# A change to a kernel

A Trainium2 kernel in raw Bass. Each change is traced through the code before it is run; then its result is given, and at the end why.

## The inputs

From the reference program:

~~~python
kernel_name = 'mk_xattn_ffn_d1_seqx_r8_c1fb85'
~~~

The reference program's inputs, by name, type and shape:

~~~text
x: float32 [32, 64, 128]
ctx_768: float32 [32, 64, 96]
L0_xattn_Wq: float32 [128, 128]
L0_xattn_Wk: float32 [128, 96]
L0_xattn_Wv: float32 [128, 96]
L0_xattn_Wo: float32 [128, 128]
L0_ffn_Wr: float32 [128, 8]
L0_ffn_W1: float32 [8, 128, 512]
L0_ffn_b1: float32 [8, 512]
L0_ffn_W2: float32 [8, 512, 128]
L0_ffn_b2: float32 [8, 128]
~~~

## The kernel

This version passes the check below. Parts that the changes do not touch are left out, as marked.

~~~python
import numpy as np
from contextlib import ExitStack
import concourse.bass as bass
from concourse import mybir
from concourse.alu_op_type import AluOpType as ALU
B, S, D = 32, 64, 128
KV = 96
H = 16
DK = D // H
E, F = 8, 512
P = 128
TOK = B * S
TILES = TOK // P
GROUPS = 4
GB = B // GROUPS
GT = TILES // GROUPS
GC = TOK // GROUPS
HP = H // 2
C = HP // 2
VC = 2 * DK + 2
FC = F // P
RW = D + 4
MEAN, VAR, RSTD, TOP = D, D + 1, D + 2, D + 3
SLOTS = TILES
CODES = E * SLOTS
JOBS = TILES + E - 1
JC = JOBS + 1
EARLY = TILES - 4
EPS = 1e-5
NOWHERE = 4095
def build(nc, a):
    f32, f16, i32, u32 = mybir.dt.float32, mybir.dt.float16, mybir.dt.int32, mybir.dt.uint32
    ACT, AX = mybir.ActivationFunctionType, mybir.AxisListType
    ds = bass.ds
    ctx = ExitStack()
    with ctx:
        def sb(name, shape, dt=f32):
            return ctx.enter_context(nc.sbuf_tensor(name, shape, dt))
        def sem(name):
            return ctx.enter_context(nc.semaphore(name))
        ident = sb("ident", [P, P])
        parity = sb("parity", [P, 2])
        wq, wo = sb("wq", [D, D]), sb("wo", [D, D])
        wk, wv = sb("wk", [KV, D]), sb("wv", [KV, D])
        wr = sb("wr", [D, E])
        ctx_t = sb("ctx_t", [KV, TOK])
        rows = sb("rows", [P, TILES, RW])
        stats = sb("stats", [P, TILES, 6])
        moments = sb("moments", [P, TILES, 2])
        rstd1 = sb("rstd1", [P, TILES])
        zero = sb("zero", [P, 1])
        neg_half, eps = sb("neg_half", [P, TILES]), sb("eps", [P, TILES])
        q_t = sb("q_t", [D, TOK])
        k_t = sb("k_t", [D, TOK])
        k_diag = sb("k_diag", [D, HP, TOK])
        v_diag = sb("v_diag", [P, B, C, 2, VC])
# ... lines 57 to 60 left out
        xn = work[:, :].rearrange("p (t d) -> p t d", t=TILES)
# ... lines 62 to 70 left out
        xn2 = sb("xn2", [P, D])
        xn2_t = sb("xn2_t", [D, P])
        top = sb("top", [P, 1])
        logit = sb("logit", [P, TILES, E])
        gexp = sb("gexp", [P, E])
        gsum = sb("gsum", [P, TILES])
        tri = sb("tri", [P, P], f16)
        ones = sb("ones", [P, P], f16)
        first = sb("first", [P, E])
        token1 = sb("token1", [P, TILES])
        count_up = sb("count_up", [P, P])
        position = sb("position", [P, P], f16)
        code_row = sb("code_row", [P, CODES], f16)
        partition = sb("partition", [P, 1])
        cand = sb("cand", [P, TILES, E])
        best = sb("best", [P, TILES])
        onehot = sb("onehot", [P, TILES, E], f16)
# ... lines 88 to 107 left out
        w1 = sb("w1", [D, E * F])
        w2 = sb("w2", [P, E * FC * D])
        b1 = sb("b1", [P, E * F])
        b2 = sb("b2", [P, E * D])
        NG, NR, NI = 6, 3, 3
# ... lines 113 to 120 left out
        res = sb("res", [P, NR, D])
        bank = [ctx.enter_context(nc.psum_tensor(f"bank{i}", [P, 512], f32)) for i in range(8)]
        x_mid = nc.dram_tensor("x_mid", [TOK, RW], f32, kind="Internal").ap()
        wk_in, w_in, ctx_in, const_in, ffn_in = sem("wk_in"), sem("w_in"), sem("ctx_in"), sem("const_in"), sem("ffn_in")
        x_in = [sem(f"x_in{g}") for g in range(GROUPS)]
        zero_set, filled = sem("zero_set"), sem("filled")
        zeroed = [sem(f"zeroed{g}") for g in range(GROUPS)]
        v_fixed = sem("v_fixed")
        stats_done, moments_done, rstd1_in, rstd1_done, xn_done = (
            sem("stats_done"), sem("moments_done"), sem("rstd1_in"), sem("rstd1_done"), sem("xn_done"))
        k_done, v_done, xt_done, q_done = sem("k_done"), sem("v_done"), sem("xt_done"), sem("q_done")
        k_out, v_out0, v_out1, xt_out, q_out = (
            sem("k_out"), sem("v_out0"), sem("v_out1"), sem("xt_out"), sem("q_out"))
        k_diag_in = sem("k_diag_in")
        v_now_done = sem("v_now_done")
        q_par_done, s_done, max_done, sub_done = sem("q_par_done"), sem("s_done"), sem("max_done"), sem("sub_done")
        st_done, exp_done, pv_done = sem("st_done"), sem("exp_done"), sem("pv_done")
        den_done, o_done, ot_done, ot_out, proj_done = (
            sem("den_done"), sem("o_done"), sem("ot_done"), sem("ot_out"), sem("proj_done"))
        xm_done, stats2_done, moments2_done, vare_done, rstd2_done, xn2_done = (
            sem("xm_done"), sem("stats2_done"), sem("moments2_done"), sem("vare_done"),
            sem("rstd2_done"), sem("xn2_done"))
        x2t_done, x2t_out, route_done, top_done, logit_done, gsum_done, row_done = (
            sem("x2t_done"), sem("x2t_out"), sem("route_done"), sem("top_done"),
            sem("logit_done"), sem("gsum_done"), sem("row_done"))
# ... lines 146 to 157 left out
        def after(eng, s, n):
            if not (isinstance(n, int) and n <= 0):
                eng.wait_ge(s, n)
# ... lines 161 to 167 left out
        def valid(i, n):
            return not isinstance(i, int) or 0 <= i < n
        def has_job(q, n):
            return not isinstance(q, int) or 0 <= n < JOBS
        FIRST = NR + 2
        AHEAD = 4
        def all_jobs(eng, do_job, at_start):
            at_start(0, 0)
            for n in range(FIRST):
                do_job(0, n)
            turns = (JOBS - FIRST - AHEAD) // NG
            with eng.Fori(0, turns) as q:
                at_start(q, FIRST)
                for n in range(FIRST, FIRST + NG):
                    do_job(q, n)
            at_start(0, FIRST + turns * NG)
            for n in range(FIRST + turns * NG, JOBS):
                do_job(0, n)
        def at(i, n):
            return isinstance(i, int) and i == n
        CONSTS = ((parity, "parity"), (tri, "tri"), (first, "first"), (token1, "token1"), (count_up, "count_up"),
                  (position, "position"), (code_row, "code_row"), (partition, "partition"))
        LAG_XM, LAG_ROUTE, LAG_ROW = 3, 4, 5
        PEEL, ATT_END = LAG_ROW, TILES + LAG_ROW
        def place_v(g, m, half, par):
            n = g * GB + m
            dst = v_diag[half * S:(half + 1) * S, n:n + GB - 1:2, :, par, half * DK:(half + 1) * DK]
            src = bank[3 + g % 2][m * S:(m + 1) * S, :].rearrange("p (t c m h d) -> p t c m h d", t=GT, m=2, h=2, d=DK)[:, :, :, half, par, :]
            return dst, src
        block = ctx.enter_context(nc.Block())
        @block.sync
        def _(sp):
            sp.dma_start(wk[:, :], a["wk"]).then_inc(wk_in, 16)
            sp.dma_start(ctx_t[:, :], a["ctx_t"]).then_inc(ctx_in, 16)
            xr = a["x"].rearrange("p (t d) -> p t d", d=D)
            for g in range(GROUPS):
                sp.dma_start(rows[:, g * GT:(g + 1) * GT, 0:D], xr[:, g * GT:(g + 1) * GT, :]).then_inc(x_in[g], 16)
            for dst, name in ((wv, "wv"), (wq, "wq"), (ident, "ident"), (wo, "wo"), (wr, "wr")):
                sp.dma_start(dst[:, :], a[name]).then_inc(w_in, 16)
            for dst, name in CONSTS:
                sp.dma_start(dst[:, :], a[name]).then_inc(const_in, 16)
            for g in range(GROUPS):
                sp.wait_ge(k_out, g + 1)
                sp.wait_ge(zeroed[g], 1)
                for hp in range(HP):
                    r = slice(hp * 2 * DK, (hp + 1) * 2 * DK)
                    c = slice(g * GC, (g + 1) * GC)
                    sp.dma_start(k_diag[r, hp, c], k_t[r, c]).then_inc(k_diag_in, 16)
            sp.dma_start(b1[:, :], a["b1"].partition_broadcast(P)).then_inc(ffn_in, 16)
            sp.dma_start(b2[:, :], a["b2"].partition_broadcast(P)).then_inc(ffn_in, 16)
            sp.dma_start(w1[:, :], a["w1"]).then_inc(ffn_in, 16)
            sp.dma_start(w2[:, :], a["w2"]).then_inc(ffn_in, 16)
            mid = x_mid.rearrange("(t p) w -> p t w", p=P)
            with sp.Fori(0, TILES) as t:
                sp.wait_ge(row_kept, t + 1)
                sp.wait_ge(row_done, t + 1)
                sp.dma_start(mid[:, ds(t, 1), :], rows[:, ds(t, 1), :]).then_inc(rows_out, 16)
        @block.tensor
        def _(pe):
            mm = nc.tensor.matmul
            def project_q(g):
                pe.wait_ge(xt_out, g + 1)
                after(pe, q_out, g - 1)
                mm(bank[6 + g % 2][:, :], wq[:, :], q_t[:, g * GC:(g + 1) * GC], start=True, stop=True).then_inc(q_done, 1)
            k_banks = (0, 1, 2, 5)
            pe.wait_ge(wk_in, 16)
            pe.wait_ge(ctx_in, 16)
            for g in range(GROUPS):
                mm(bank[k_banks[g]][:, :], wk[:, :], ctx_t[:, g * GC:(g + 1) * GC], start=True, stop=True).then_inc(k_done, 1)
            pe.wait_ge(w_in, 5 * 16)
            for g in range(GROUPS):
                after(pe, v_out0, 4 * (g - 1))
                after(pe, v_out1, 4 * (g - 1))
                for i in range(GT):
                    t = g * GT + i
                    last = mm(bank[3 + g % 2][:, i * D:(i + 1) * D], ctx_t[:, t * P:(t + 1) * P], wv[:, :], start=True, stop=True)
                last.then_inc(v_done, 1)
            for g in range(GROUPS):
                pe.wait_ge(xn_done, (g + 1) * GT)
                pe.wait_ge(k_out, g + 1)
                for i in range(GT):
                    last = nc.tensor.transpose(bank[k_banks[g]][:, i * P:(i + 1) * P], xn[:, g * GT + i, :], ident[:, :])
                last.then_inc(xt_done, 1)
                if g:
                    project_q(g - 1)
            project_q(GROUPS - 1)
            pe.wait_ge(k_diag_in, GROUPS * HP * 16)
            pe.wait_ge(v_fixed, 1)
            pe.wait_ge(q_out, GROUPS)
            pe.wait_ge(v_out0, 4 * GROUPS)
            pe.wait_ge(v_out1, 4 * GROUPS)
            def half_step(p, j):
                b = 2 * p + j
# ... lines 261 to 270 left out
                if valid(b - 2, B):
# ... lines 272 to 276 left out
                    for c in range(C):
                        for m in range(2):
                            n = 2 * c + m
                            last = mm(bank[4][j * S:(j + 1) * S, n * VC:(n + 1) * VC], p_t[:, j, n * S:(n + 1) * S],
                                      v_now[:, c, m, :] if j else v_diag[:, ds(b - 2, 1), c, m, :], start=True, stop=True)
                    last.then_inc(pv_done, 1)
            def iteration(p):
                half_step(p, 0)
                if valid(p - 2, TILES):
                    pe.wait_ge(o_done, p - 1)
                    after(pe, ot_out, p - 2)
                    nc.tensor.transpose(bank[6][:, 0:P], o_sb[:, :], ident[:, :]).then_inc(ot_done, 1)
                if valid(p - LAG_ROUTE, TILES):
                    pe.wait_ge(x2t_out, p - LAG_ROUTE + 1)
                    mm(bank[5][:, P:P + E], xn2_t[:, :], wr[:, :], start=True, stop=True).then_inc(route_done, 1)
                half_step(p, 1)
                if valid(p - 2, TILES):
                    pe.wait_ge(ot_out, p - 1)
                    after(pe, xm_done, p - 2)
                    mm(bank[7][:, 0:D], o_t[:, :], wo[:, :], start=True, stop=True).then_inc(proj_done, 1)
                if valid(p - LAG_XM, TILES):
                    pe.wait_ge(xn2_done, p - LAG_XM + 1)
                    after(pe, logit_done, p - LAG_XM)
                    nc.tensor.transpose(bank[5][:, 0:P], xn2[:, :], ident[:, :]).then_inc(x2t_done, 1)
                if at(p, TILES + 1):
                    count(0, EARLY)
                if at(p, TILES + 2):
                    mark(0, EARLY)
            def count(t0, t1):
                pe.wait_ge(onehot_done, 1 if t0 == 0 else 2)
                out = bank[0][:, 0:(TILES + 1) * E].rearrange("p (t e) -> p t e", e=E)
# ... lines 308 to 329 left out
            def expert_of(j):
                return pe.value_load(job_i[0:1, ds(j, 1)], min_val=0, max_val=E - 1)
            def transpose_x(q, n):
                j, k = q * NG + n, n % 2
                pe.wait_ge(xf_done, j + 1)
                after(pe, xft_out, j - 1)
                nc.tensor.transpose(bank[6 + k][:, 0:P], xf[:, k, :], ident[:, :]).then_inc(xft_done, 1)
# ... lines 337 to 348 left out
            def down(q, n):
# ... lines 350 to 353 left out
                for c in range(FC):
                    last = mm(bank[4 + k][:, 0:D], hid_t[:, k, c * P:(c + 1) * P], w2[:, ds(e * (FC * D) + c * D, D)],
                              start=c == 0, stop=c == FC - 1)
                last.then_inc(y_done, 1)
            expert = {}
            def load_experts(q, n):
                for m in (n - 1, n):
                    if has_job(q, m):
                        expert[m] = expert_of(q * NG + m)
            def do_job(q, n):
                up(q, n)
                if has_job(q, n - 1):
                    down(q, n - 1)
                if has_job(q, n + 2):
                    transpose_x(q, n + 2)
                if n not in LAST and has_job(q, n + 1):
                    expert[n + 1] = expert_of(q * NG + n + 1)
                transpose_h(q, n)
            LAST = (FIRST - 1, FIRST + NG - 1)
            transpose_x(0, 0)
            transpose_x(0, 1)
            all_jobs(pe, do_job, load_experts)
            down(0, JOBS - 1)
        @block.scalar
        def _(act):
            go = nc.scalar.activation
            act.wait_ge(zero_set, 1)
            go(k_diag[:, :, 0:GC], zero[:, 0:1].unsqueeze(2).to_broadcast([P, HP, GC]), ACT.Copy).then_inc(zeroed[0], 1)
            k_banks = (0, 1, 2, 5)
            for g in range(GROUPS):
                act.wait_ge(k_done, g + 1)
                go(k_t[:, g * GC:(g + 1) * GC], bank[k_banks[g]][:, :], ACT.Copy).then_inc(k_out, 1)
            for g in range(GROUPS):
                act.wait_ge(v_done, g + 1)
                for half in range(2):
                    for par in range(2):
                        go(*place_v(g, 1, half, par), ACT.Copy).then_inc(v_out1, 1)
            def move_q(g):
                act.wait_ge(q_done, g + 1)
                go(q_t[:, g * GC:(g + 1) * GC], bank[6 + g % 2][:, :], ACT.Copy).then_inc(q_out, 1)
            for g in range(GROUPS):
# ... lines 395 to 403 left out
            def iteration(p):
                if valid(2 * p - 1, B):
                    exps(2 * p - 1, 1)
                if valid(p - 2, TILES):
                    act.wait_ge(ot_done, p - 1)
                    after(act, proj_done, p - 2)
                    go(o_t[:, :], bank[6][:, 0:P], ACT.Copy).then_inc(ot_out, 1)
                if valid(2 * p, B):
                    exps(2 * p, 0)
                if valid(p - LAG_XM, TILES):
                    act.wait_ge(x2t_done, p - LAG_XM + 1)
                    after(act, route_done, p - LAG_XM)
                    go(xn2_t[:, :], bank[5][:, 0:P], ACT.Copy).then_inc(x2t_out, 1)
                if valid(p - LAG_ROUTE, TILES):
                    t = p - LAG_ROUTE
                    after(act, gsum_done, t)
                    act.wait_ge(logit_done, t + 1)
                    go(gexp[:, :], logit[:, ds(t, 1), :].rearrange("p a e -> p (a e)"), ACT.Exp,
                       accum_out=gsum[:, ds(t, 1)]).then_inc(gsum_done, 1)
            pipeline(act, iteration, PEEL, TILES, ATT_END)
            def move_x(q, n):
                j, k = q * NG + n, n % 2
                act.wait_ge(xft_done, j + 1)
                after(act, h_done, j - 1)
                go(xf_t[:, k, :], bank[6 + k][:, 0:P], ACT.Copy).then_inc(xft_out, 1)
# ... lines 429 to 433 left out
            def do_job(q, n):
                if has_job(q, n + 2):
                    move_x(q, n + 2)
                gelu(q, n)
            act.wait_ge(table_done, 1)
            go(table[:, :], bank[1][0:CODES, 0:P], ACT.Copy).then_inc(table_out, 1)
            move_x(0, 0)
            move_x(0, 1)
            all_jobs(act, do_job, lambda q, n: None)
        @block.vector
        def _(dve):
            v = nc.vector
            v.memset(k_diag[:, :, GC:2 * GC], 0.0).then_inc(zeroed[1], 1)
            for g in range(GROUPS):
                dve.wait_ge(x_in[g], 16)
                for t in range(g * GT, (g + 1) * GT):
                    v.bn_stats(stats[:, t, :], rows[:, t, 0:D]).then_inc(stats_done, 1)
            dve.wait_ge(stats_done, TILES)
            for t in range(TILES):
                v.bn_aggr(moments[:, t, :], stats[:, t, :]).then_inc(moments_done, 1)
            def move_v(g):
                dve.wait_ge(v_done, g + 1)
                for half in range(2):
                    for par in range(2):
                        v.tensor_copy(*place_v(g, 0, half, par)).then_inc(v_out0, 1)
            move_v(0)
            move_v(1)
            dve.wait_ge(rstd1_done, 1)
            for t in range(TILES):
                v.tensor_scalar(xn[:, t, :], rows[:, t, 0:D], moments[:, t, 0:1], rstd1[:, t:t + 1],
                                ALU.subtract, ALU.mult).then_inc(xn_done, 1)
            move_v(2)
            move_v(3)
            weighted = bank[4][:, 0:2 * C * VC].rearrange("p (n w) -> p n w", w=VC)
            def largest(b, j):
                dve.wait_ge(s_done, b + 1)
                v.reduce_max(s_max[:, j, :], bank[j][:, :].rearrange("p (h k) -> p h k", h=HP), AX.X).then_inc(max_done, 1)
            def shift(b, j):
                dve.wait_ge(max_done, b + 1)
                after(dve, st_done, b - 1)
                v.tensor_tensor(s_sub[:, j, :].rearrange("p (h k) -> p h k", h=HP), bank[j][:, :].rearrange("p (h k) -> p h k", h=HP),
                                s_max[:, j, :].unsqueeze(2).to_broadcast([P, HP, S]), ALU.subtract).then_inc(sub_done, 1)
            def iteration(p):
                o, m, r, w = p - 2, p - LAG_XM, p - LAG_ROUTE, p - LAG_ROW
                if valid(o, TILES):
                    dve.wait_ge(pv_done, 2 * (o + 1))
                    v.reciprocal(den[:, :, :], weighted[:, :, 2 * DK:VC]).then_inc(den_done, 1)
                if valid(m, TILES):
                    dve.wait_ge(proj_done, m + 1)
                    after(dve, row_kept, m)
                    v.tensor_tensor(row[:, 0:D], bank[7][:, 0:D], rows[:, ds(m, 1), 0:D].rearrange("p a d -> p (a d)"), ALU.add).then_inc(xm_done, 1)
                if valid(o, TILES):
                    dve.wait_ge(den_done, o + 1)
                    after(dve, ot_done, o)
                    v.tensor_tensor(o_sb[:, :].rearrange("p (n m d) -> p n m d", n=2 * C, m=2),
                                    weighted[:, :, 0:2 * DK].rearrange("p n (m d) -> p n m d", m=2),
                                    den[:, :, :].unsqueeze(3).to_broadcast([P, 2 * C, 2, DK]), ALU.mult).then_inc(o_done, 1)
                if valid(2 * p, B):
                    largest(2 * p, 0)
                if valid(m, TILES):
                    dve.wait_ge(xm_done, m + 1)
                    v.bn_stats(stats2[:, :], row[:, 0:D]).then_inc(stats2_done, 1)
                if valid(2 * p, B):
                    shift(2 * p, 0)
                if valid(m, TILES):
                    dve.wait_ge(stats2_done, m + 1)
                    dve.sem_inc(dve_met, 1)
                    v.bn_aggr(row[:, MEAN:VAR + 1], stats2[:, :]).then_inc(moments2_done, 1)
                if at(p, TILES):
                    choose(0, EARLY)
                if valid(w, TILES):
                    dve.wait_ge(gsum_done, w + 1)
                    v.reciprocal(rows[:, ds(w, 1), TOP:RW].rearrange("p a d -> p (a d)"), gsum[:, ds(w, 1)]).then_inc(row_done, 1)
                if valid(r, TILES):
                    dve.wait_ge(route_done, r + 1)
                    v.reduce_max(top[:, :], bank[5][:, P:P + E], AX.X).then_inc(top_done, 1)
                if valid(2 * p + 1, B):
                    largest(2 * p + 1, 1)
                if valid(r, TILES):
                    dve.wait_ge(top_done, r + 1)
                    v.tensor_scalar(logit[:, ds(r, 1), :].rearrange("p a e -> p (a e)"), bank[5][:, P:P + E],
                                    top[:, :], None, ALU.subtract).then_inc(logit_done, 1)
                if valid(2 * p + 1, B):
                    shift(2 * p + 1, 1)
                if at(p, TILES + 1):
                    locate(0, EARLY)
                if at(p, TILES + 2):
                    place(0, EARLY)
            steps = [0]
            def then(ins):
                steps[0] += 1
                ins.then_inc(step, 1)
                dve.wait_ge(step, steps[0])
            def choose(t0, t1):
                n = t1 - t0
                dve.wait_ge(logit_done, t1)
                if t0 == 0:
                    dve.wait_ge(const_in, len(CONSTS) * 16)
                t = slice(t0, t1)
                then(v.scalar_tensor_tensor(cand[:, t, :], logit[:, t, :], 0.0, first[:, :].unsqueeze(1).to_broadcast([P, n, E]),
                                            ALU.is_ge, ALU.mult))
                then(v.reduce_max(best[:, t], cand[:, t, :], AX.X))
                v.tensor_tensor(onehot[:, t, :], cand[:, t, :], best[:, t].unsqueeze(2).to_broadcast([P, n, E]), ALU.is_equal).then_inc(onehot_done, 1)
            def locate(t0, t1):
                n, t = t1 - t0, slice(t0, t1)
# ... lines 539 to 573 left out
            def expert_of(j):
                return dve.value_load(job_i[0:1, ds(j, 1)], min_val=0, max_val=E - 1)
            def norm_x(q, n):
                j, k, g = q * NG + n, n % 2, n % NG
                dve.wait_ge(got[g], (q + n // NG + 1) * 16)
                after(dve, xft_done, j - 1)
                v.tensor_scalar(xf[:, k, :], gathered[:, g, 0:D], gathered[:, g, MEAN:MEAN + 1],
                                gathered[:, g, RSTD:RSTD + 1], ALU.subtract, ALU.mult).then_inc(xf_done, 1)
# ... lines 582 to 586 left out
            def finish(q, n):
                j, k, g, r = q * NG + n, n % 2, n % NG, n % NR
                dve.wait_ge(y_done, j + 1)
                v.tensor_tensor(yb[:, k, :], bank[4 + k][:, 0:D], b2[:, ds(expert[n] * D, D)], ALU.add).then_inc(yb_done, 1)
                dve.wait_ge(yb_done, j + 1)
                after(dve, put[r], (q * (NG // NR) + n // NR) * 16)
                v.scalar_tensor_tensor(res[:, r, :], yb[:, k, :], gathered[:, g, TOP:RW], gathered[:, g, 0:D],
                                       ALU.mult, ALU.add).then_inc(res_done, 1)
            expert = {}
            def load_experts(q, n):
                for m in (n - 1, n):
                    if has_job(q, m):
                        expert[m] = expert_of(q * NG + m)
            def do_job(q, n):
                bias_h(q, n)
                if n not in LAST and has_job(q, n + 1):
                    expert[n + 1] = expert_of(q * NG + n + 1)
                if has_job(q, n - 1):
                    finish(q, n - 1)
                if has_job(q, n + 3):
                    norm_x(q, n + 3)
            LAST = (FIRST - 1, FIRST + NG - 1)
            dve.wait_ge(ffn_in, 4 * 16)
            for n in range(3):
                norm_x(0, n)
# ... lines 612 to 614 left out
        def _(pool):
            g_ = nc.gpsimd
            n_filled = [0]
            def alone(ins):
                n_filled[0] += 1
                ins.then_inc(filled, 1)
                pool.wait_ge(filled, n_filled[0])
            g_.memset(zero[:, :], 0.0).then_inc(zero_set, 1)
            alone(g_.memset(neg_half[:, :], -0.5))
            alone(g_.memset(eps[:, :], EPS))
            g_.memset(k_diag[:, :, 2 * GC:3 * GC], 0.0).then_inc(zeroed[2], 1)
            pool.wait_ge(moments_done, TILES)
            g_.tensor_tensor(rstd1[:, :], moments[:, :, 1], eps[:, :], ALU.add).then_inc(rstd1_in, 1)
            pool.wait_ge(rstd1_in, 1)
            g_.tensor_tensor(rstd1[:, :], rstd1[:, :], neg_half[:, :], ALU.pow).then_inc(rstd1_done, 1)
            g_.memset(k_diag[:, :, 3 * GC:4 * GC], 0.0).then_inc(zeroed[3], 1)
            pool.wait_ge(rstd1_done, 1)
            pool.wait_ge(zeroed[2], 1)
            pool.wait_ge(zeroed[3], 1)
            for h in range(2):
                r = slice(h * S, (h + 1) * S)
                alone(g_.memset(v_diag[r, :, :, :, (1 - h) * DK:(2 - h) * DK], 0.0))
                alone(g_.memset(v_diag[r, :, :, :, 2 * DK:VC], 0.0))
                alone(g_.memset(v_diag[r, :, :, :, 2 * DK + h:2 * DK + h + 1], 1.0))
            alone(g_.memset(ones[:, :], 1.0))
            pool.sem_inc(v_fixed, 1)
            pool.wait_ge(const_in, len(CONSTS) * 16)
            pool.wait_ge(q_out, GROUPS)
            def spread_q(b, j):
                after(pool, s_done, b - 1)
# ... lines 645 to 647 left out
            def iteration(p):
                if valid(2 * p + 1, B):
                    spread_q(2 * p + 1, 1)
                if valid(2 * p - 1, B):
                    after(pool, pv_done, 2 * p - 2)
                    pool.sem_inc(pool_met, 1)
                    g_.tensor_copy(v_now[:, :, :, :], v_diag[:, ds(2 * p - 1, 1), :, :, :].rearrange("p a c m w -> p (a c) m w")).then_inc(v_now_done, 1)
                if valid(2 * p + 2, B):
                    spread_q(2 * p + 2, 0)
                if valid(p - LAG_XM, TILES):
                    t = p - LAG_XM
                    pool.wait_ge(moments2_done, t + 1)
                    g_.tensor_tensor(vare[:, :], row[:, VAR:RSTD], eps[:, 0:1], ALU.add).then_inc(vare_done, 1)
                    pool.wait_ge(vare_done, t + 1)
                    g_.tensor_tensor(row[:, RSTD:TOP], vare[:, :], neg_half[:, 0:1], ALU.pow).then_inc(rstd2_done, 1)
                    g_.tensor_tensor(xc[:, :], row[:, 0:D], row[:, MEAN:VAR].to_broadcast([P, D]), ALU.subtract).then_inc(rstd2_done, 1)
                    pool.wait_ge(rstd2_done, 2 * (t + 1))
                    after(pool, x2t_done, t)
                    g_.tensor_tensor(xn2[:, :], xc[:, :], row[:, RSTD:TOP].to_broadcast([P, D]), ALU.mult).then_inc(xn2_done, 1)
                    g_.tensor_copy(rows[:, ds(t, 1), 0:TOP].rearrange("p a d -> p (a d)"), row[:, 0:TOP]).then_inc(row_kept, 1)
# ... lines 668 to 684 left out
            def scatter(q, n):
                j, r = q * NG + n, n % NR
                pool.wait_ge(res_done, j + 1)
                pool.sem_inc(pool_met, 1)
                if n % NI == 0:
                    copy_indices(q, n, to_now, to_row, to_done)
                g_.indirect_dma_start(out=a["out"], out_offset=bass.IndirectOffsetOnAxis(ap=to_now[:, n // NI % 2, n % NI:n % NI + 1].bitcast(u32), axis=0),
                                      in_=res[:, r, :], in_offset=None, bounds_check=TOK - 1, oob_is_err=False).then_inc(put[r], 16)
            def do_job(q, n):
                if has_job(q, n + AHEAD):
                    gather(q, n + AHEAD)
                if has_job(q, n - 2):
                    scatter(q, n - 2)
            for n in range(AHEAD):
                gather(0, n)
            all_jobs(pool, do_job, lambda q, n: None)
            scatter(0, JOBS - 2)
            scatter(0, JOBS - 1)
            for r in range(NR):
                pool.wait_ge(put[r], len(range(r, JOBS, NR)) * 16)
    return nc
_INS = ["x", "ctx_t", "wq", "wk", "wv", "wo", "wr", "w1", "b1", "w2", "b2",
        "ident", "parity", "tri", "first", "token1", "count_up", "position", "code_row", "partition"]
def kernel(x, ctx_768, L0_xattn_Wq, L0_xattn_Wk, L0_xattn_Wv, L0_xattn_Wo,
           L0_ffn_Wr, L0_ffn_W1, L0_ffn_b1, L0_ffn_W2, L0_ffn_b2):
    import concourse.bacc as bacc
    from concourse.bass_utils import run_bass_kernel_spmd
    c = np.ascontiguousarray
    data = {
        "x": c(np.asarray(x).reshape(TILES, P, D).transpose(1, 0, 2)).reshape(P, TILES * D),
        "ctx_t": c(np.asarray(ctx_768).reshape(TOK, KV).T),
        "wq": c(np.asarray(L0_xattn_Wq).T), "wk": c(np.asarray(L0_xattn_Wk).T),
        "wv": c(np.asarray(L0_xattn_Wv).T),
        "wo": c(np.asarray(L0_xattn_Wo).T.reshape(C, 2, 2, DK, D).transpose(0, 2, 1, 3, 4)).reshape(D, D),
# ... lines 719 to 730 left out
        "partition": np.arange(P, dtype=np.float32).reshape(P, 1),
        "count_up": np.broadcast_to(np.arange(P, dtype=np.float32), (P, P)).copy(),
    }
    nc = bacc.Bacc("TRN2", target_bir_lowering=False, num_devices=1)
    arrays, aps = {}, {}
    for name in _INS:
        arrays[f"in_{name}"] = data[name]
        aps[name] = nc.dram_tensor(f"in_{name}", data[name].shape, mybir.dt.from_np(data[name].dtype), kind="ExternalInput").ap()
    aps["out"] = nc.dram_tensor("out_x", [TOK, D], mybir.dt.float32, kind="ExternalOutput").ap()
# ... lines 740 to 743 left out
~~~

## The check

Each version is built for the chip and then run in the instruction-level simulator with its race detector on. The run must end, and the outputs must be finite and agree with the reference within bounds. A version can fail by a data race, a semaphore race, a deadlock, NaN or inf, wrong values, a read of memory that it has not written, or a refusal by the build. The simulator fills memory that was never written with NaN and refuses most reads of bytes that still belong to an earlier tile.

## Change 1, to the kernel above

~~~diff
--- before.py
+++ after.py
@@ -27,6 +27,9 @@
 JC = JOBS + 1
 EARLY = TILES - 4
 EPS = 1e-5
+KV_PARTS = {"wk": D, "wv": D, "ctx_t": TOK}
+CONST_PARTS = {"ident": P, "wq": D, "wo": D, "wr": E, "parity": 2, "first": E, "token1": TILES, "count_up": P, "partition": 1}
+CONST16_PARTS = {"tri": P, "position": P, "code_row": CODES}
 NOWHERE = 4095
 def build(nc, a):
     f32, f16, i32, u32 = mybir.dt.float32, mybir.dt.float16, mybir.dt.int32, mybir.dt.uint32
@@ -38,12 +41,25 @@
             return ctx.enter_context(nc.sbuf_tensor(name, shape, dt))
         def sem(name):
             return ctx.enter_context(nc.semaphore(name))
-        ident = sb("ident", [P, P])
-        parity = sb("parity", [P, 2])
-        wq, wo = sb("wq", [D, D]), sb("wo", [D, D])
-        wk, wv = sb("wk", [KV, D]), sb("wv", [KV, D])
-        wr = sb("wr", [D, E])
-        ctx_t = sb("ctx_t", [KV, TOK])
+        parts = {}
+        def packed(name, rows_, widths, dt=f32):
+            whole, at_ = sb(name, [rows_, sum(widths.values())], dt), 0
+            for part, w in widths.items():
+                parts[part], at_ = whole[:, at_:at_ + w], at_ + w
+            return whole
+        kv_in = packed("kv_in", KV, KV_PARTS)
+        wk, wv, ctx_t = parts["wk"], parts["wv"], parts["ctx_t"]
+        consts = packed("consts", P, CONST_PARTS)
+        ident, wq, wo, wr = parts["ident"], parts["wq"], parts["wo"], parts["wr"]
+        parity = parts["parity"]
+        first = parts["first"]
+        token1 = parts["token1"]
+        count_up = parts["count_up"]
+        partition = parts["partition"]
+        consts16 = packed("consts16", P, CONST16_PARTS, f16)
+        tri = parts["tri"]
+        position = parts["position"]
+        code_row = parts["code_row"]
         rows = sb("rows", [P, TILES, RW])
         stats = sb("stats", [P, TILES, 6])
         moments = sb("moments", [P, TILES, 2])
@@ -74,14 +90,7 @@
         logit = sb("logit", [P, TILES, E])
         gexp = sb("gexp", [P, E])
         gsum = sb("gsum", [P, TILES])
-        tri = sb("tri", [P, P], f16)
         ones = sb("ones", [P, P], f16)
-        first = sb("first", [P, E])
-        token1 = sb("token1", [P, TILES])
-        count_up = sb("count_up", [P, P])
-        position = sb("position", [P, P], f16)
-        code_row = sb("code_row", [P, CODES], f16)
-        partition = sb("partition", [P, 1])
         cand = sb("cand", [P, TILES, E])
         best = sb("best", [P, TILES])
         onehot = sb("onehot", [P, TILES, E], f16)
@@ -121,8 +130,9 @@
         res = sb("res", [P, NR, D])
         bank = [ctx.enter_context(nc.psum_tensor(f"bank{i}", [P, 512], f32)) for i in range(8)]
         x_mid = nc.dram_tensor("x_mid", [TOK, RW], f32, kind="Internal").ap()
-        wk_in, w_in, ctx_in, const_in, ffn_in = sem("wk_in"), sem("w_in"), sem("ctx_in"), sem("const_in"), sem("ffn_in")
-        x_in = [sem(f"x_in{g}") for g in range(GROUPS)]
+        const16_in, const_in, ffn_in = sem("const16_in"), sem("const_in"), sem("ffn_in")
+        ctx_in = [sem("ctx_in0"), sem("ctx_in1")]
+        x_in = [sem("x_in0"), sem("x_in1")]
         zero_set, filled = sem("zero_set"), sem("filled")
         zeroed = [sem(f"zeroed{g}") for g in range(GROUPS)]
         v_fixed = sem("v_fixed")
@@ -131,7 +141,7 @@
         k_done, v_done, xt_done, q_done = sem("k_done"), sem("v_done"), sem("xt_done"), sem("q_done")
         k_out, v_out0, v_out1, xt_out, q_out = (
             sem("k_out"), sem("v_out0"), sem("v_out1"), sem("xt_out"), sem("q_out"))
-        k_diag_in = sem("k_diag_in")
+        k_diag_in = [sem("k_diag_in0"), sem("k_diag_in1")]
         v_now_done = sem("v_now_done")
         q_par_done, s_done, max_done, sub_done = sem("q_par_done"), sem("s_done"), sem("max_done"), sem("sub_done")
         st_done, exp_done, pv_done = sem("st_done"), sem("exp_done"), sem("pv_done")
@@ -172,22 +182,20 @@
         FIRST = NR + 2
         AHEAD = 4
         def all_jobs(eng, do_job, at_start):
-            at_start(0, 0)
+            at_start(0, 0, FIRST)
             for n in range(FIRST):
                 do_job(0, n)
             turns = (JOBS - FIRST - AHEAD) // NG
             with eng.Fori(0, turns) as q:
-                at_start(q, FIRST)
+                at_start(q, FIRST, NG)
                 for n in range(FIRST, FIRST + NG):
                     do_job(q, n)
-            at_start(0, FIRST + turns * NG)
+            at_start(0, FIRST + turns * NG, JOBS - FIRST - turns * NG)
             for n in range(FIRST + turns * NG, JOBS):
                 do_job(0, n)
         def at(i, n):
             return isinstance(i, int) and i == n
-        CONSTS = ((parity, "parity"), (tri, "tri"), (first, "first"), (token1, "token1"), (count_up, "count_up"),
-                  (position, "position"), (code_row, "code_row"), (partition, "partition"))
-        LAG_XM, LAG_ROUTE, LAG_ROW = 3, 4, 5
+        LAG_XM, LAG_ROUTE, LAG_LOGIT, LAG_ROW = 3, 4, 5, 6
         PEEL, ATT_END = LAG_ROW, TILES + LAG_ROW
         def place_v(g, m, half, par):
             n = g * GB + m
@@ -197,22 +205,22 @@
         block = ctx.enter_context(nc.Block())
         @block.sync
         def _(sp):
-            sp.dma_start(wk[:, :], a["wk"]).then_inc(wk_in, 16)
-            sp.dma_start(ctx_t[:, :], a["ctx_t"]).then_inc(ctx_in, 16)
             xr = a["x"].rearrange("p (t d) -> p t d", d=D)
-            for g in range(GROUPS):
-                sp.dma_start(rows[:, g * GT:(g + 1) * GT, 0:D], xr[:, g * GT:(g + 1) * GT, :]).then_inc(x_in[g], 16)
-            for dst, name in ((wv, "wv"), (wq, "wq"), (ident, "ident"), (wo, "wo"), (wr, "wr")):
-                sp.dma_start(dst[:, :], a[name]).then_inc(w_in, 16)
-            for dst, name in CONSTS:
-                sp.dma_start(dst[:, :], a[name]).then_inc(const_in, 16)
-            for g in range(GROUPS):
-                sp.wait_ge(k_out, g + 1)
-                sp.wait_ge(zeroed[g], 1)
+            sp.dma_start(kv_in[:, 0:2 * D + GC], a["kv_in"][:, 0:2 * D + GC]).then_inc(ctx_in[0], 16)
+            sp.dma_start(rows[:, 0:2 * GT, 0:D], xr[:, 0:2 * GT, :]).then_inc(x_in[0], 16)
+            sp.dma_start(kv_in[:, 2 * D + GC:], a["kv_in"][:, 2 * D + GC:]).then_inc(ctx_in[1], 16)
+            sp.dma_start(rows[:, 2 * GT:, 0:D], xr[:, 2 * GT:, :]).then_inc(x_in[1], 16)
+            sp.dma_start(consts[:, :], a["consts"]).then_inc(const_in, 16)
+            for g0, g1 in ((0, 1), (1, GROUPS)):
+                sp.wait_ge(k_out, g1)
+                for g in range(g0, g1):
+                    sp.wait_ge(zeroed[g], 1)
                 for hp in range(HP):
                     r = slice(hp * 2 * DK, (hp + 1) * 2 * DK)
-                    c = slice(g * GC, (g + 1) * GC)
-                    sp.dma_start(k_diag[r, hp, c], k_t[r, c]).then_inc(k_diag_in, 16)
+                    c = slice(g0 * GC, g1 * GC)
+                    sp.dma_start(k_diag[r, hp, c], k_t[r, c]).then_inc(k_diag_in[g0], 16)
+                if g0 == 0:
+                    sp.dma_start(consts16[:, :], a["consts16"]).then_inc(const16_in, 16)
             sp.dma_start(b1[:, :], a["b1"].partition_broadcast(P)).then_inc(ffn_in, 16)
             sp.dma_start(b2[:, :], a["b2"].partition_broadcast(P)).then_inc(ffn_in, 16)
             sp.dma_start(w1[:, :], a["w1"]).then_inc(ffn_in, 16)
@@ -230,11 +238,11 @@
                 after(pe, q_out, g - 1)
                 mm(bank[6 + g % 2][:, :], wq[:, :], q_t[:, g * GC:(g + 1) * GC], start=True, stop=True).then_inc(q_done, 1)
             k_banks = (0, 1, 2, 5)
-            pe.wait_ge(wk_in, 16)
-            pe.wait_ge(ctx_in, 16)
+            pe.wait_ge(ctx_in[0], 16)
             for g in range(GROUPS):
+                if g == 1:
+                    pe.wait_ge(ctx_in[1], 16)
                 mm(bank[k_banks[g]][:, :], wk[:, :], ctx_t[:, g * GC:(g + 1) * GC], start=True, stop=True).then_inc(k_done, 1)
-            pe.wait_ge(w_in, 5 * 16)
             for g in range(GROUPS):
                 after(pe, v_out0, 4 * (g - 1))
                 after(pe, v_out1, 4 * (g - 1))
@@ -242,6 +250,7 @@
                     t = g * GT + i
                     last = mm(bank[3 + g % 2][:, i * D:(i + 1) * D], ctx_t[:, t * P:(t + 1) * P], wv[:, :], start=True, stop=True)
                 last.then_inc(v_done, 1)
+            pe.wait_ge(const_in, 16)
             for g in range(GROUPS):
                 pe.wait_ge(xn_done, (g + 1) * GT)
                 pe.wait_ge(k_out, g + 1)
@@ -251,8 +260,8 @@
                 if g:
                     project_q(g - 1)
             project_q(GROUPS - 1)
-            pe.wait_ge(k_diag_in, GROUPS * HP * 16)
-            pe.wait_ge(v_fixed, 1)
+            pe.wait_ge(k_diag_in[0], HP * 16)
+            pe.wait_ge(v_fixed, 2)
             pe.wait_ge(q_out, GROUPS)
             pe.wait_ge(v_out0, 4 * GROUPS)
             pe.wait_ge(v_out1, 4 * GROUPS)
@@ -281,23 +290,25 @@
                                       v_now[:, c, m, :] if j else v_diag[:, ds(b - 2, 1), c, m, :], start=True, stop=True)
                     last.then_inc(pv_done, 1)
             def iteration(p):
+                if at(p, GT):
+                    pe.wait_ge(k_diag_in[1], HP * 16)
                 half_step(p, 0)
                 if valid(p - 2, TILES):
                     pe.wait_ge(o_done, p - 1)
                     after(pe, ot_out, p - 2)
                     nc.tensor.transpose(bank[6][:, 0:P], o_sb[:, :], ident[:, :]).then_inc(ot_done, 1)
                 if valid(p - LAG_ROUTE, TILES):
-                    pe.wait_ge(x2t_out, p - LAG_ROUTE + 1)
-                    mm(bank[5][:, P:P + E], xn2_t[:, :], wr[:, :], start=True, stop=True).then_inc(route_done, 1)
+                    pe.wait_ge(xn2_done, p - LAG_ROUTE + 1)
+                    after(pe, logit_done, p - LAG_ROUTE)
+                    nc.tensor.transpose(bank[5][:, 0:P], xn2[:, :], ident[:, :]).then_inc(x2t_done, 1)
                 half_step(p, 1)
                 if valid(p - 2, TILES):
                     pe.wait_ge(ot_out, p - 1)
                     after(pe, xm_done, p - 2)
                     mm(bank[7][:, 0:D], o_t[:, :], wo[:, :], start=True, stop=True).then_inc(proj_done, 1)
-                if valid(p - LAG_XM, TILES):
-                    pe.wait_ge(xn2_done, p - LAG_XM + 1)
-                    after(pe, logit_done, p - LAG_XM)
-                    nc.tensor.transpose(bank[5][:, 0:P], xn2[:, :], ident[:, :]).then_inc(x2t_done, 1)
+                if valid(p - LAG_ROUTE, TILES):
+                    pe.wait_ge(x2t_out, p - LAG_ROUTE + 1)
+                    mm(bank[5][:, P:P + E], xn2_t[:, :], wr[:, :], start=True, stop=True).then_inc(route_done, 1)
                 if at(p, TILES + 1):
                     count(0, EARLY)
                 if at(p, TILES + 2):
@@ -356,8 +367,8 @@
                               start=c == 0, stop=c == FC - 1)
                 last.then_inc(y_done, 1)
             expert = {}
-            def load_experts(q, n):
-                for m in (n - 1, n):
+            def load_experts(q, n, count):
+                for m in range(n - 1, n + count):
                     if has_job(q, m):
                         expert[m] = expert_of(q * NG + m)
             def do_job(q, n):
@@ -366,10 +377,7 @@
                     down(q, n - 1)
                 if has_job(q, n + 2):
                     transpose_x(q, n + 2)
-                if n not in LAST and has_job(q, n + 1):
-                    expert[n + 1] = expert_of(q * NG + n + 1)
                 transpose_h(q, n)
-            LAST = (FIRST - 1, FIRST + NG - 1)
             transpose_x(0, 0)
             transpose_x(0, 1)
             all_jobs(pe, do_job, load_experts)
@@ -383,6 +391,11 @@
             for g in range(GROUPS):
                 act.wait_ge(k_done, g + 1)
                 go(k_t[:, g * GC:(g + 1) * GC], bank[k_banks[g]][:, :], ACT.Copy).then_inc(k_out, 1)
+            for h in range(2):
+                r = slice(h * S, (h + 1) * S)
+                last = go(v_diag[r, :, :, :, (1 - h) * DK:(2 - h) * DK].rearrange("p b c m d -> p (b c m) d"),
+                          zero[r, 0:1].unsqueeze(2).to_broadcast([S, B * C * 2, DK]), ACT.Copy)
+            last.then_inc(v_fixed, 1)
             for g in range(GROUPS):
                 act.wait_ge(v_done, g + 1)
                 for half in range(2):
@@ -410,12 +423,12 @@
                     go(o_t[:, :], bank[6][:, 0:P], ACT.Copy).then_inc(ot_out, 1)
                 if valid(2 * p, B):
                     exps(2 * p, 0)
-                if valid(p - LAG_XM, TILES):
-                    act.wait_ge(x2t_done, p - LAG_XM + 1)
-                    after(act, route_done, p - LAG_XM)
+                if valid(p - LAG_ROUTE, TILES):
+                    act.wait_ge(x2t_done, p - LAG_ROUTE + 1)
+                    after(act, route_done, p - LAG_ROUTE)
                     go(xn2_t[:, :], bank[5][:, 0:P], ACT.Copy).then_inc(x2t_out, 1)
-                if valid(p - LAG_ROUTE, TILES):
-                    t = p - LAG_ROUTE
+                if valid(p - LAG_LOGIT, TILES):
+                    t = p - LAG_LOGIT
                     after(act, gsum_done, t)
                     act.wait_ge(logit_done, t + 1)
                     go(gexp[:, :], logit[:, ds(t, 1), :].rearrange("p a e -> p (a e)"), ACT.Exp,
@@ -439,31 +452,30 @@
             go(table[:, :], bank[1][0:CODES, 0:P], ACT.Copy).then_inc(table_out, 1)
             move_x(0, 0)
             move_x(0, 1)
-            all_jobs(act, do_job, lambda q, n: None)
+            all_jobs(act, do_job, lambda q, n, count: None)
         @block.vector
         def _(dve):
             v = nc.vector
             v.memset(k_diag[:, :, GC:2 * GC], 0.0).then_inc(zeroed[1], 1)
-            for g in range(GROUPS):
-                dve.wait_ge(x_in[g], 16)
-                for t in range(g * GT, (g + 1) * GT):
+            for half in range(2):
+                dve.wait_ge(x_in[half], 16)
+                for t in range(half * 2 * GT, (half + 1) * 2 * GT):
                     v.bn_stats(stats[:, t, :], rows[:, t, 0:D]).then_inc(stats_done, 1)
-            dve.wait_ge(stats_done, TILES)
-            for t in range(TILES):
-                v.bn_aggr(moments[:, t, :], stats[:, t, :]).then_inc(moments_done, 1)
+                dve.wait_ge(stats_done, (half + 1) * 2 * GT)
+                for t in range(half * 2 * GT, (half + 1) * 2 * GT):
+                    v.bn_aggr(moments[:, t, :], stats[:, t, :]).then_inc(moments_done, 1)
             def move_v(g):
                 dve.wait_ge(v_done, g + 1)
                 for half in range(2):
                     for par in range(2):
                         v.tensor_copy(*place_v(g, 0, half, par)).then_inc(v_out0, 1)
-            move_v(0)
-            move_v(1)
-            dve.wait_ge(rstd1_done, 1)
-            for t in range(TILES):
-                v.tensor_scalar(xn[:, t, :], rows[:, t, 0:D], moments[:, t, 0:1], rstd1[:, t:t + 1],
-                                ALU.subtract, ALU.mult).then_inc(xn_done, 1)
-            move_v(2)
-            move_v(3)
+            for half in range(2):
+                dve.wait_ge(rstd1_done, half + 1)
+                for t in range(half * 2 * GT, (half + 1) * 2 * GT):
+                    v.tensor_scalar(xn[:, t, :], rows[:, t, 0:D], moments[:, t, 0:1], rstd1[:, t:t + 1],
+                                    ALU.subtract, ALU.mult).then_inc(xn_done, 1)
+                move_v(2 * half)
+                move_v(2 * half + 1)
             weighted = bank[4][:, 0:2 * C * VC].rearrange("p (n w) -> p n w", w=VC)
             def largest(b, j):
                 dve.wait_ge(s_done, b + 1)
@@ -474,7 +486,7 @@
                 v.tensor_tensor(s_sub[:, j, :].rearrange("p (h k) -> p h k", h=HP), bank[j][:, :].rearrange("p (h k) -> p h k", h=HP),
                                 s_max[:, j, :].unsqueeze(2).to_broadcast([P, HP, S]), ALU.subtract).then_inc(sub_done, 1)
             def iteration(p):
-                o, m, r, w = p - 2, p - LAG_XM, p - LAG_ROUTE, p - LAG_ROW
+                o, m, r, w = p - 2, p - LAG_XM, p - LAG_LOGIT, p - LAG_ROW
                 if valid(o, TILES):
                     dve.wait_ge(pv_done, 2 * (o + 1))
                     v.reciprocal(den[:, :, :], weighted[:, :, 2 * DK:VC]).then_inc(den_done, 1)
@@ -528,7 +540,8 @@
                 n = t1 - t0
                 dve.wait_ge(logit_done, t1)
                 if t0 == 0:
-                    dve.wait_ge(const_in, len(CONSTS) * 16)
+                    dve.wait_ge(const_in, 16)
+                    dve.wait_ge(const16_in, 16)
                 t = slice(t0, t1)
                 then(v.scalar_tensor_tensor(cand[:, t, :], logit[:, t, :], 0.0, first[:, :].unsqueeze(1).to_broadcast([P, n, E]),
                                             ALU.is_ge, ALU.mult))
@@ -593,19 +606,16 @@
                 v.scalar_tensor_tensor(res[:, r, :], yb[:, k, :], gathered[:, g, TOP:RW], gathered[:, g, 0:D],
                                        ALU.mult, ALU.add).then_inc(res_done, 1)
             expert = {}
-            def load_experts(q, n):
-                for m in (n - 1, n):
+            def load_experts(q, n, count):
+                for m in range(n - 1, n + count):
                     if has_job(q, m):
                         expert[m] = expert_of(q * NG + m)
             def do_job(q, n):
                 bias_h(q, n)
-                if n not in LAST and has_job(q, n + 1):
-                    expert[n + 1] = expert_of(q * NG + n + 1)
                 if has_job(q, n - 1):
                     finish(q, n - 1)
                 if has_job(q, n + 3):
                     norm_x(q, n + 3)
-            LAST = (FIRST - 1, FIRST + NG - 1)
             dve.wait_ge(ffn_in, 4 * 16)
             for n in range(3):
                 norm_x(0, n)
@@ -623,22 +633,23 @@
             alone(g_.memset(neg_half[:, :], -0.5))
             alone(g_.memset(eps[:, :], EPS))
             g_.memset(k_diag[:, :, 2 * GC:3 * GC], 0.0).then_inc(zeroed[2], 1)
-            pool.wait_ge(moments_done, TILES)
-            g_.tensor_tensor(rstd1[:, :], moments[:, :, 1], eps[:, :], ALU.add).then_inc(rstd1_in, 1)
-            pool.wait_ge(rstd1_in, 1)
-            g_.tensor_tensor(rstd1[:, :], rstd1[:, :], neg_half[:, :], ALU.pow).then_inc(rstd1_done, 1)
+            for half in range(2):
+                t = slice(half * 2 * GT, (half + 1) * 2 * GT)
+                pool.wait_ge(moments_done, (half + 1) * 2 * GT)
+                g_.tensor_tensor(rstd1[:, t], moments[:, t, 1], eps[:, t], ALU.add).then_inc(rstd1_in, 1)
+                pool.wait_ge(rstd1_in, half + 1)
+                g_.tensor_tensor(rstd1[:, t], rstd1[:, t], neg_half[:, t], ALU.pow).then_inc(rstd1_done, 1)
             g_.memset(k_diag[:, :, 3 * GC:4 * GC], 0.0).then_inc(zeroed[3], 1)
-            pool.wait_ge(rstd1_done, 1)
+            pool.wait_ge(rstd1_done, 2)
             pool.wait_ge(zeroed[2], 1)
             pool.wait_ge(zeroed[3], 1)
             for h in range(2):
                 r = slice(h * S, (h + 1) * S)
-                alone(g_.memset(v_diag[r, :, :, :, (1 - h) * DK:(2 - h) * DK], 0.0))
                 alone(g_.memset(v_diag[r, :, :, :, 2 * DK:VC], 0.0))
                 alone(g_.memset(v_diag[r, :, :, :, 2 * DK + h:2 * DK + h + 1], 1.0))
             alone(g_.memset(ones[:, :], 1.0))
             pool.sem_inc(v_fixed, 1)
-            pool.wait_ge(const_in, len(CONSTS) * 16)
+            pool.wait_ge(const_in, 16)
             pool.wait_ge(q_out, GROUPS)
             def spread_q(b, j):
                 after(pool, s_done, b - 1)
@@ -697,14 +708,13 @@
                     scatter(q, n - 2)
             for n in range(AHEAD):
                 gather(0, n)
-            all_jobs(pool, do_job, lambda q, n: None)
+            all_jobs(pool, do_job, lambda q, n, count: None)
             scatter(0, JOBS - 2)
             scatter(0, JOBS - 1)
             for r in range(NR):
                 pool.wait_ge(put[r], len(range(r, JOBS, NR)) * 16)
     return nc
-_INS = ["x", "ctx_t", "wq", "wk", "wv", "wo", "wr", "w1", "b1", "w2", "b2",
-        "ident", "parity", "tri", "first", "token1", "count_up", "position", "code_row", "partition"]
+_INS = ["x", "kv_in", "consts", "consts16", "w1", "b1", "w2", "b2"]
 def kernel(x, ctx_768, L0_xattn_Wq, L0_xattn_Wk, L0_xattn_Wv, L0_xattn_Wo,
            L0_ffn_Wr, L0_ffn_W1, L0_ffn_b1, L0_ffn_W2, L0_ffn_b2):
     import concourse.bacc as bacc
@@ -731,6 +741,8 @@
         "partition": np.arange(P, dtype=np.float32).reshape(P, 1),
         "count_up": np.broadcast_to(np.arange(P, dtype=np.float32), (P, P)).copy(),
     }
+    for whole, names in (("kv_in", KV_PARTS), ("consts", CONST_PARTS), ("consts16", CONST16_PARTS)):
+        data[whole] = np.concatenate([data[n] for n in names], axis=1)
     nc = bacc.Bacc("TRN2", target_bir_lowering=False, num_devices=1)
     arrays, aps = {}, {}
     for name in _INS:
~~~

### Trace

1. The hunks, in the diff's order.
- New width tables `KV_PARTS`, `CONST_PARTS`, `CONST16_PARTS`; separate SBUF tensors become slices of `kv_in`, `consts`, `consts16`.
- `wk_in`, `w_in`, `ctx_in` become the pair `ctx_in` plus `const_in`, with a new `const16_in`; `x_in` and `k_diag_in` become pairs.
- `all_jobs` passes a count to `at_start`; `CONSTS` goes; the lags become `LAG_XM, LAG_ROUTE, LAG_LOGIT, LAG_ROW = 3, 4, 5, 6`.
- SP merges its loads and writes k_diag in two rounds.
- PE has new load waits, `v_fixed` 2, a k_diag wait at `p == GT`, and the xn2 transpose and the route matmul of bank 5 moved.
- ACT zeroes half of v_diag; its route copy and exp follow the new lags.
- DVE works in two halves, r becomes `p - LAG_LOGIT`, and `choose` waits on the new loads.
- Both `load_experts` load all of a turn's experts at once.
- Pool computes `rstd1` in two halves and drops one memset per h.
- `_INS` and the host concatenations change.

2. Packed loads. Sizes: D = 128, GC = 512, TOK = 2048. `kv_in` is 128 + 128 + 2048 columns wide. The first DMA brings columns 0:768, which are wk, wv and ctx_t 0:512. PE waits `ctx_in[0]` for g = 0 and `ctx_in[1]` before g = 1, so each k matmul reads loaded columns. The wv matmuls come after both waits. ident is first used by the xn transposes, after `pe.wait_ge(const_in, 16)`; wq, wo and wr are used later still. The host concatenates in the order of the same dictionaries, so offsets agree. The slice names keep two dimensions, so `wk[:, :]` still indexes.

3. x halves. `x_in[0]` covers tiles 0 to 7. DVE waits it, runs 8 `bn_stats`, waits `stats_done` 8, and runs 8 `bn_aggr`. Pool waits `moments_done` 8 and 16, adds, waits `rstd1_in` 1 and 2, and raises `rstd1_done` to 1 and 2. DVE waits those values before each half of xn. PE wants `xn_done` 4, 8, 12 and 16. For g = 2, v matmuls wait `v_out0` 4, supplied by `move_v(0)`, which follows only xn of half 0. No loop arises.

4. k_diag. The first SP round waits `k_out` 1 and `zeroed[0]`, and sends 8 DMAs onto `k_diag_in[0]` (128). The second waits `k_out` 4 and `zeroed[1]` to `[3]`, and puts 8 DMAs on `k_diag_in[1]`. PE waits 128 on each, and both are full totals. Does `p == 4` come soon enough for the second? Batch 8 is column 512, and half_step sets `b = 2 * p + j`, so b = 8 belongs to p = 4. The scoring lines of half_step are left out, so this closes only as far as the index shown.

5. v_diag zeros. ACT writes columns (1-h)*8 to (2-h)*8 on partitions h*64 onward, disjoint from `place_v`'s half*8 columns and from Pool's 16:18. `zero` is covered by ACT's `zero_set` wait. The merge of b, c, m has steps 144, 36 and 18, so it is one regular dimension of 256. Only the second instruction increments; the Trainium skill describes ScalarE's queue as strict FIFO. `v_fixed` gets one increment from ACT and one from Pool, and PE waits 2, so both are needed. Pool reads odd batches of v_diag for v_now; its `q_out` 4 wait names ACT increments issued after the zeros and after the `v_out1` copies that fill odd batches.

6. Expert loads. JOBS = 23, FIRST = 5, NG = 6, so turns = 14 // 6 = 2. The first call loads 0 to 4, the loop n = 4 to 10, the last call 16 to 22. Each `down` or `finish` of n - 1 finds its key. bias_h is partly left out, and the register room is not known from the page.

7. Lag of the logits in DVE. `r = p - LAG_LOGIT = p - 5`, so `logit_done` is incremented in DVE iterations p = 5, 6, ... for tiles 0, 1, .... After iteration p it stands at p - 4. After p = 15 it stands at 11.

8. Does `choose` still find its tiles? In DVE iteration: `if at(p, TILES): choose(0, EARLY)`, with `EARLY = TILES - 4` unchanged, so 12. `choose` begins with `dve.wait_ge(logit_done, t1)`, which is `logit_done >= 12`. At p = 16 the count is 11. The twelfth increment is tile 11, r = 16 - 5 = 11, issued in the same iteration by `v.tensor_scalar(logit[:, ds(r, 1), :]...)`, and that line stands after `choose`. Only DVE raises `logit_done` in the printed code. DVE would therefore wait for its own later instruction. Under the old lag, r = p - 4, iterations up to 15 gave 12 and the wait was met. This hang does not depend on any schedule.

9. PE against DVE, earlier. At p = 5 PE now does `after(pe, logit_done, p - LAG_ROUTE)`, a wait for 1, before `half_step(p, 1)`. DVE in p = 5 raises `logit_done` to 1 only after `largest(2 * p + 1, 1)`, which waits `s_done` 12. If batch 11 is scored in half_step(5, 1), as `b = 2 * p + j` suggests, PE and DVE wait on each other already at p = 5. The old transpose stood after `half_step(p, 1)`, which broke that cycle. The scoring lines are left out, so this one is likely and not proved.

10. Other lag places. ACT's exp at t = p - 5 waits `logit_done` t + 1 in the same iteration number, with DVE's row reciprocal at p - 6 waiting `gsum_done` one iteration later, which is consistent. The route matmul at the end of PE's iteration p feeds `route_done` p - 3, and DVE wants p - 4 at iteration p. These agree.

11. Weighing. The loads, halves and zero fills close. Two waits on `logit_done` do not. The probable one stops PE and DVE at p = 5; failing that, step 8 stops DVE at p = 16 on every schedule, since 11 increments can never meet a wait of 12. Both are the same class, so the forecast is a deadlock.

Verdict before the run: it deadlocks (chance of passing: 2 in 100).

### Result

The version deadlocked.

~~~text
DeadlockException: Deadlock detected!
simulate(): machine quiescent with 11 timeline(s) still parked — deadlock:
  Core 0: PE waits for DVE, DVE waits for PE.
  The program has branches, so an instruction said to be still to come may never run.
  Core 0: PE is stuck at I-378 (Matmult, kernel.py:303): logit_done (Sem153) is 0 and must be >= 1. DVE I-2108 (TensorScalarPtr, kernel.py:526) would add 1, but comes 1 instruction after I-2106, where DVE is stuck; 6 more instructions would add to it.
  Core 0: DVE is stuck at I-2106 (TensorReduce, kernel.py:482): s_done (Sem132) is 11 and must be >= 12. PE I-381 (Matmult, kernel.py:273) would add 1, but comes 2 instructions after I-378, where PE is stuck; 2 more instructions would add to it.
  Core 0: ACT is stuck at I-1709 (EventSemaphore, just before kernel.py:416): st_done (Sem135) is 10 and must be >= 11. PE I-387 (Matmult, kernel.py:278) would add 1, but comes 7 instructions after I-378, where PE is stuck; 3 more instructions would add to it.
  Core 0: SP is stuck at I-3475 (FusedRegOps
~~~

## Trying a fix

Step 9 found it: `logit_done` 0 against 1 holds PE at I-378, and `s_done` 11 against 12 holds DVE at I-2106. The logits must precede `largest(2 * p + 1, 1)`, which keeps PE's new order. Step 8's wait needs `choose` after them. The message is cut at SP.

~~~diff
--- before.py
+++ after.py
@@ -512,6 +512,4 @@
                     dve.sem_inc(dve_met, 1)
                     v.bn_aggr(row[:, MEAN:VAR + 1], stats2[:, :]).then_inc(moments2_done, 1)
-                if at(p, TILES):
-                    choose(0, EARLY)
                 if valid(w, TILES):
                     dve.wait_ge(gsum_done, w + 1)
@@ -520,11 +518,11 @@
                     dve.wait_ge(route_done, r + 1)
                     v.reduce_max(top[:, :], bank[5][:, P:P + E], AX.X).then_inc(top_done, 1)
-                if valid(2 * p + 1, B):
-                    largest(2 * p + 1, 1)
-                if valid(r, TILES):
                     dve.wait_ge(top_done, r + 1)
                     v.tensor_scalar(logit[:, ds(r, 1), :].rearrange("p a e -> p (a e)"), bank[5][:, P:P + E],
                                     top[:, :], None, ALU.subtract).then_inc(logit_done, 1)
+                if at(p, TILES):
+                    choose(0, EARLY)
                 if valid(2 * p + 1, B):
+                    largest(2 * p + 1, 1)
                     shift(2 * p + 1, 1)
                 if at(p, TILES + 1):
~~~

DVE's logits for tile p - 5 need only `route_done` p - 4, from PE's iteration p - 1, so `logit_done` reaches p - 4 before DVE needs half_step(p, 1). At p = 16 the twelfth increment is issued before `choose` waits for 12, and PE wants `onehot_done` only at p = 17. No count changes. The remaining risk is a race in the loop or in the left-out routing lines, which the deadlock kept from running. Chance of passing: 82 in 100.

The patched version passed the check.

The run confirms that the patched order ends with correct outputs; the patched version was not run on a chip. The patch cures the cycle at p = 5 and, by the count, the wait for 12 at p = 16, though no run tested the move of `choose` alone. It gives up the interleaving of the two chains: `largest(2 * p + 1, 1)` no longer stands between the `top` reduction and the wait for it, nor the logit write between `largest` and `shift`. PE's transpose could instead return behind `half_step(p, 1)`, at the cost of that part of the change (not run). That would break only the cycle at p = 5: `choose(0, EARLY)` would still have to move behind the twelfth logit write.

## Why change 1 failed

The rule is from the code and the message: a wait cannot be met by an increment queued behind the instruction it blocks. Before the change PE's wait on `logit_done` stood after `half_step(p, 1)`, so the scores that `largest(2 * p + 1, 1)` needs were already issued.

The same rule decides `choose` within DVE alone. Under the old lag, `r = p - 4`, the iterations up to p = 15 had already made the 12 increments that it waits for.

The Trainium skill's page on debugging hangs lists unsatisfiable semaphore waits as a cause of kernel hangs, so a chip would be expected to hang too (not run).

The trace in hindsight. The forecast was right. Step 9 decided it. It left the scoring of batch 11 open because those lines are left out, and the message settles that. Step 8 is a second, real fault by the printed count, which the failing run did not reach. Steps 4 and 6 also rested on left-out lines.

To carry over. When a stage's lag is raised or a wait is moved inside a software pipeline, compare per iteration the position of each wait with that of the increment meeting it, on the other engine or on the same one, and recheck every consumer (here `choose` at p = TILES) against the new count.
